# Gated state-space layer, causal 16-head attention and top-two expert feed-forward network

A Trainium2 kernel in raw Bass, and a series of changes to it. Each change is traced through the code, then its result is given.

Five engine programs run in one block, and hand-placed semaphores order every exchange between them. The state-space and attention phases walk over pairs of batch rows through `pairs`, with buffers that alternate by `p` and `j`, and end in `hand_over`, where each engine drains and waits for a count of 5. The expert weights are then transposed by the tensor engine into `bank[1]` to `bank[3]`, copied out by the scalar engine, and for the gate and up weights the vector engine subtracts that copy to form a low part. The router picks two experts per token in `route`, Pool scatters the rows into `slots`, a tile loop runs the experts, `finish` adds the results to `x_nat`, and the scalar engine's `norm` normalises them.

## The inputs

The reference program's inputs, by name, type and shape:

~~~text
x: float32 [32, 128, 128]
ctx_1024: float32 [32, 128, 128]
L0_attn_W_in: float32 [128, 642]
L0_attn_conv_w: float32 [4, 1, 384]
L0_attn_conv_b: float32 [384]
L0_attn_dt_bias: float32 [2]
L0_attn_A_log: float32 [2]
L0_attn_D: float32 [2]
L0_attn_norm_scale: float32 [256]
L0_attn_W_out: float32 [256, 128]
L0_xattn_wq: float32 [128, 128]
L0_xattn_wk: float32 [128, 128]
L0_xattn_wv: float32 [128, 128]
L0_xattn_wo: float32 [128, 128]
L0_ffn_router_w: float32 [8, 128]
L0_ffn_gate_w: float32 [8, 512, 128]
L0_ffn_up_w: float32 [8, 512, 128]
L0_ffn_down_w: float32 [8, 128, 512]
~~~

## The kernel

This version passes the check below. Parts that the changes do not touch are left out, as marked.

~~~python
from contextlib import ExitStack
import concourse.bass as bass
from concourse import mybir
F32 = mybir.dt.float32
F32R = mybir.dt.float32r
BF16 = mybir.dt.bfloat16
I32 = mybir.dt.int32
ALU = mybir.AluOpType
ACT = mybir.ActivationFunctionType
AX_X = mybir.AxisListType.X
P = 128
EPS = 1e-5
NEG = -30000.0
def build(nc, t, out):
    NB, S, D = t["x"].shape
    DI = t["L0_attn_W_out"].shape[0]
    NH = t["L0_attn_D"].shape[0]
    TAPS, _, CC = t["L0_attn_conv_w"].shape
    NS = (CC - DI) // 2
    NPAIR = NB // 2
    assert (S, D, DI, NH, TAPS, NS) == (P, P, 2 * P, 2, 4, 64)
    ZX = DI
    DTC = DI + CC
# ... lines 24 to 26 left out
    with ExitStack() as ctx:
        own = [ctx]
        def sb(name, shape, dt=F32):
            return own[-1].enter_context(nc.sbuf_tensor(name, shape, dt))
        def sem(name):
            return ctx.enter_context(nc.semaphore(name))
        def sem2(name):
            return [sem(name + "0"), sem(name + "1")]
        bank = [ctx.enter_context(nc.psum_tensor(f"bank{i}", [P, 512], F32)) for i in range(8)]
        ident = sb("ident", [P, P])
        x_nat = sb("x_nat", [P, NB, D])
        minus_half = sb("minus_half", [P, 2])
        eps_pool = sb("eps_pool", [P, 2])
        spare_pool = sb("spare_pool", [1, 1])
        spare_dve = sb("spare_dve", [1, 1])
        xr = [[sb(f"xr{p}{j}", [P, D]) for j in range(2)] for p in range(2)]
        stats = [[sb(f"stats{p}{j}", [P, 6]) for j in range(2)] for p in range(2)]
        mv = [sb(f"mv{p}", [P, 2, 2]) for p in range(2)]
        v_eps = [sb(f"v_eps{p}", [P, 2]) for p in range(2)]
        r_ln = [sb(f"r_ln{p}", [P, 2]) for p in range(2)]
        early = ExitStack()
# ... lines 48 to 94 left out
        HEADS, HD, HG = 16, 8, 4
        NPART = 3
        KROWS = NPART * NPART * HD
# ... lines 98 to 105 left out
        a_T = [sb(f"a_T{p}", [P, 2, 2 * S]) for p in range(2)]
        qk_part = [sb(f"qk_part{p}", [P, NPART, 2, 2 * S], BF16) for p in range(2)]
        qk_rest = sb("qk_rest", [P, 2, 2 * S])
        stack = [[sb(f"stack{p}{s_}", [KROWS, HEADS, 2 * S], BF16) for s_ in range(2)] for p in range(2)]
        v_pad = [[sb(f"v_pad{p}{j}", [P, HEADS, 32]) for j in range(2)] for p in range(2)]
        mx = [sb(f"mx{j}", [P, HEADS]) for j in range(2)]
        nm_part = [sb(f"nm_part{j}", [P, P // HEADS, HEADS], BF16) for j in range(2)]
        nm_rest = [sb(f"nm_rest{j}", [P, HEADS]) for j in range(2)]
        nm_T = [sb(f"nm_T{j}", [NPART * HEADS, P], BF16) for j in range(2)]
        pT = [sb(f"pT{j}", [P, HG, HG * P]) for j in range(2)]
        att = [sb(f"att{j}", [P, HG * P]) for j in range(2)]
        inv = [sb(f"inv{j}", [P, HG * P]) for j in range(2)]
        scr = [nc.dram_tensor(f"scr{p}", (HEADS, 5, HD, 2, 2 * S), BF16, kind="Internal").ap() for p in range(2)]
        early.close()
        own.pop()
        NE = t["L0_ffn_gate_w"].shape[0]
        F = t["L0_ffn_gate_w"].shape[1]
        FC = F // P
        TOPK = 2
        TOKENS = NB * S
        NTILE = TOKENS * TOPK // P + NE
        CAP = TOKENS + P
        PAD_ROW = NE * CAP
        WIDE = D + 2
        slots = nc.dram_tensor("slots", (PAD_ROW + P, WIDE), F32, kind="Internal").ap()
        parts = nc.dram_tensor("parts", (TOKENS * TOPK + 2 * P, D), F32, kind="Internal").ap()
# ... lines 132 to 181 left out
        NG = NB // 4
# ... lines 183 to 220 left out
        tr_ps, aT_r, qk_ps, qa_r, q_st, v_ps, v_r = (sem(n) for n in ("tr_ps", "aT_r", "qk_ps", "qa_r", "q_split", "v_ps", "v_r"))
        scr_w, st_ld = sem2("scratch_written"), sem2("stack_loaded")
        s_ps, red = sem2("s_ps"), sem("red")
        nm_s, nmT_ps, nmT_r = sem("nm_split"), sem("nmT_ps"), sem("nmT_r")
        t_ps, p_r, pv_ps, att_r = sem("t_ps"), sem("p_r"), sem("pv_ps"), sem("att_r")
        z2_ps, lnz, inv_r, an_r, o2_ps, o2_r = (sem(n) for n in ("z2_ps", "lnz", "inv_r", "an_r", "o2_ps", "o2_r"))
        spare_w = sem("spare_written")
        early_done = sem("early_phases_done")
        c3, rw_ld, rw_t, rw_r = sem("consts3"), sem("rw_loaded"), sem("rw_turned"), sem("rw_ready")
        pad_w, pad_d = sem("pad_row_written"), sem("pad_rows_placed")
        row_c, r_tr, r_T, r_lg = sem("row_copied"), sem("r_tr"), sem("r_T"), sem("r_logits")
        rt, r_ex, r_cnt, r_slot, sc_d = sem("rt_chain"), sem("r_ex"), sem("r_cnt"), sem("r_slot"), sem2("scattered")
        tab = sem("table_chain")
        wn_ld = [sem(f"wn_ld{k}") for k in range(3)]
        wn_tr, wn_hi, wn_lo = sem("wn_tr"), sem("wn_hi"), sem("wn_lo")
        xs_ld = sem2("xs_loaded")
        m_tr, m_hi, m_lo, m_g, m_u = (sem(n) for n in ("m_tr", "m_hi", "m_lo", "m_g", "m_u"))
        m_sg, m_hid, m_ht, m_hT, m_o, m_y, m_ix = (sem(n) for n in ("m_sg", "m_hid", "m_ht", "m_hT", "m_o", "m_y", "m_ix"))
        p_sc = sem2("parts_scattered")
        f_ld = sem2("f_loaded")
        f_c, f_v, f_rr, f_bb, f_n, f_w = sem("f_chain"), sem("f_v"), sem("f_rr"), sem("f_bb"), sem("f_n"), sem2("f_written")
        block = ctx.enter_context(nc.Block())
        def hand_over(eng):
            eng.drain().then_inc(early_done, 1)
            eng.wait_ge(early_done, 5)
        NW = 9
        def wait(eng, s, v):
            if not isinstance(v, int) or v > 0:
                eng.wait_ge(s, v)
        def wait_apart(eng, s, v, written=0):
            eng.wait_ge(s, v)
            if eng is nc.gpsimd:
                wait(eng, spare_w, written)
                nc.gpsimd.tensor_tensor(spare_pool[:, :], minus_half[0:1, 0:1], minus_half[0:1, 0:1], ALU.add).then_inc(spare_w, 1)
            else:
                nc.vector.memset(spare_dve[:, :], 0.0)
        def pairs(eng, body):
            with eng.Fori(0, NPAIR // 2 - 1) as i:
                body(i * 2, 0, True, True, i)
                body(i * 2 + 1, 1, True, True, i)
            body(NPAIR - 2, 0, True, False, NPAIR // 2 - 1)
            body(NPAIR - 1, 1, False, False, NPAIR // 2 - 1)
        @block.sync
        def _(sp):
# ... lines 265 to 267 left out
            sp.dma_start(cw[:, :, :].rearrange("p k c -> p (k c)"),
                         t["L0_attn_conv_w"].rearrange("k a c -> a (k c)").to_broadcast([P, TAPS * CC])).then_inc(s_w, 16)
            sp.dma_start(cb[:, :], t["L0_attn_conv_b"][None, :].to_broadcast([3, CC])).then_inc(s_w, 16)
            sp.dma_start(w_out[:, :, :], t["L0_attn_W_out"].rearrange("(h p) e -> p h e", p=P)).then_inc(s_w, 16)
            with nc.allow_non_contiguous_dma(reason="256 scales, once"):
                sp.dma_start(nscale[:, :], t["L0_attn_norm_scale"].rearrange("(h p) -> p h", p=P)).then_inc(s_w, 16)
            for dst, name in ((a_log, "A_log"), (dt_bias, "dt_bias"), (d_skip, "D")):
                sp.dma_start(dst[:, :], t["L0_attn_" + name][None, :].to_broadcast([P, NH])).then_inc(s_w, 16)
            for g in range(2, NB // 4):
                sp.dma_start(x_nat[:, 4 * g:4 * g + 4, :], x_rows[:, 4 * g:4 * g + 4, :]).then_inc(s_xl[g], 16)
# ... lines 278 to 307 left out
            def body(n, p, nxt, nxt2, turn):
                if nxt:
                    restack(n + 1, 1 - p, turn + p)
                if nxt2:
                    load_a(n + 2, p)
# ... lines 313 to 338 left out
            def load_tile(i, q):
                at = sp.value_load(tile_row[0:1, bass.ds(i, 1)], min_val=0, max_val=PAD_ROW)
                sp.dma_start(xs_in[q][:, :], slots[bass.ds(at, P), :]).then_inc(xs_ld[q], 16)
# ... lines 342 to 350 left out
            def load_y(g, q):
                for k in range(TOPK):
                    sp.dma_start(y_in[q][:, k, :, :], by_token[:, k, bass.ds(g * 4, 4), :]).then_inc(f_ld[q], 16)
            def store(g, q):
                sp.wait_ge(f_n, g + 1)
                sp.dma_start(out_rows[:, bass.ds(g * 4, 4), :], f_o[q][:, :, :]).then_inc(f_w[q], 16)
# ... lines 357 to 367 left out
        def _(pool):
            def const(tile, fills, value):
                if const.n:
                    pool.wait_ge(s_pool, const.n)
                nc.gpsimd.memset(tile, value).then_inc(s_pool, 1)
                for op, base, pattern, cm, fill in fills:
                    const.n += 1
                    pool.wait_ge(s_pool, const.n)
                    nc.gpsimd.affine_select(out=tile, in_=tile, compare_op=op, fill=fill, base=base,
                                            pattern=pattern, channel_multiplier=cm).then_inc(s_pool, 1)
                const.n += 1
# ... lines 379 to 384 left out
            const(ones_f[:, :], [], 1.0)
            const(half_ones[:, :], [], 1.0)
            for p in range(2):
                const(xh[p][:, :, :].bitcast(F32), [], 0.0)
                const(xl[p][:, :, :].bitcast(F32), [], 0.0)
            const(minus_half[:, :], [], -0.5)
            const(eps_pool[:, :], [], EPS)
            for j in range(2):
                const(nm_part[j][:, :, :], [], 0.0)
            for q in range(HG):
                const(sel_sum[:, 32 * q:32 * q + 32], [(ALU.not_equal, -(32 * q + HD), [[0, 32]], 1, 1.0)], 0.0)
            const(sel_max[:, :, :], [(ALU.not_equal, -HEADS * i, [[-1, HEADS], [0, P]], 1, 1.0) for i in range(NPART)], 0.0)
            const(mask_q[:, :, :], [(ALU.is_gt, 0, [[0, HG], [1, P]], -1, 0.0)], NEG)
            const(mask_k[:, :, :], [(ALU.is_gt, 0, [[0, HG], [-1, P]], 1, 0.0)], NEG)
            const(wo_pad[:, :, :], [], 0.0)
# ... lines 400 to 404 left out
            def ua_step(n, j):
                wait(pool, sg_ps[j], n)
                nc.gpsimd.tensor_tensor(ua[j][:, :, :], upto[:, :, :],
                                        dt_a[:, bass.ds(n * 2 + j, 1), :].rearrange("p b h -> p (b h)")[:, :, None].to_broadcast([P, NH, S]),
                                        ALU.mult).then_inc(ua_r[j], 1)
            def skip_step(n, j):
                pool.wait_ge(w_raw[j], n + 1)
                nc.gpsimd.tensor_tensor(w_sb[j][:, :, :], w_sb[j][:, :, :], d_diag[:, :, :],
                                        ALU.add).then_inc(w_r[j], 1)
            pool.wait_ge(s_dt, 4)
            pool.wait_ge(s_prep, PREP)
            for j in range(2):
                ua_step(0, j)
            def rms_step(n, p):
                pool.wait_ge(o_ev[1], n + 1)
                nc.gpsimd.tensor_tensor(r_gate[p][:, :], ss_eps[p][:, :], minus_half[:, :], ALU.pow).then_inc(rg_r, 1)
            def ln_rstd(n, p, base):
                pool.wait_ge(ln_v, (n + base) * 2 + 2)
                nc.gpsimd.tensor_tensor(v_eps[p][:, :], mv[p][:, :, 1], eps_pool[:, :], ALU.add).then_inc(ln_e, 1)
                pool.wait_ge(ln_e, n + base + 1)
                nc.gpsimd.tensor_tensor(r_ln[p][:, :], v_eps[p][:, :], minus_half[:, :], ALU.pow).then_inc(ln_r, 1)
            def body(n, p, nxt, nxt2, turn):
                for j in range(2):
                    if nxt:
                        ua_step(n + 1, j)
                    skip_step(n, j)
                rms_step(n, p)
                ln_rstd(n, p, 0)
            pairs(pool, body)
            def body(n, p, nxt, nxt2, turn):
                ln_rstd(n, p, NPAIR)
            pairs(pool, body)
            hand_over(pool)
            made = [0]
            def const3(ins):
                made[0] += 1
                ins.then_inc(c3, 1)
            def sel3(tile, op, base_, pattern, fill):
                pool.wait_ge(c3, made[0])
                const3(nc.gpsimd.affine_select(out=tile, in_=tile, compare_op=op, fill=fill, base=base_, pattern=pattern,
                                               channel_multiplier=-1))
# ... lines 446 to 454 left out
            const3(nc.gpsimd.iota(tile_no[:, :], pattern=[[1, NTILE]], base=0, channel_multiplier=0, allow_small_or_imprecise_dtypes=True))
            const3(nc.gpsimd.memset(minus_half4[:, :], -0.5))
            assert made[0] == C3N
            def scatter(n, p, j, k):
                if j == 0 and k == 0:
                    pool.wait_ge(r_slot, n + 1)
                    wait_apart(pool, row_c, n + 1, n)
                nc.gpsimd.indirect_dma_start(out=slots, out_offset=bass.IndirectOffsetOnAxis(ap=slot_i[p][:, 2 * j + k:2 * j + k + 1], axis=0),
                                             in_=row[p][k][:, j, :], in_offset=None).then_inc(sc_d[p], 16)
            def body(n, p, nxt, nxt2, turn):
                for j in range(2):
                    for k in range(TOPK):
                        scatter(n, p, j, k)
            pairs(pool, body)
            with pool.Fori(0, NTILE // 2) as i:
                for q in range(2):
                    wait_apart(pool, m_y, i * 2 + q + 1, i * 2 + q + NPAIR)
                    nc.gpsimd.indirect_dma_start(out=parts, out_offset=bass.IndirectOffsetOnAxis(ap=part_i[q][:, 0:1], axis=0),
                                                 in_=y_out[q][:, :], in_offset=None).then_inc(p_sc[q], 16)
            with pool.Fori(0, NG // 2) as i:
                for q in range(2):
                    pool.wait_ge(f_v, i * 2 + q + 1)
                    nc.gpsimd.tensor_tensor(f_r[q][:, :], f_ve[q][:, :], minus_half4[:, :], ALU.pow).then_inc(f_rr, 1)
        def dt_products(pe, g):
            pe.wait_ge(s_xT, g + 1)
# ... lines 480 to 484 left out
        def _(pe):
# ... lines 486 to 564 left out
            def body(n, p, nxt, nxt2, turn):
                seg(n, p, 0)
                if nxt:
                    front_bc(n + 1, 1 - p)
                seg(n, p, 1)
                if nxt:
                    front_z(n + 1, 1 - p)
                yy(n, p, 0)
                if nxt:
                    front_x(n + 1, 1 - p, 0)
                yy(n, p, 1)
                oo(n, p, 0)
                if nxt:
                    front_x(n + 1, 1 - p, 1)
                oo(n, p, 1)
# ... lines 580 to 591 left out
            def front_qk(n, p):
                pe.wait_ge(aT_r, n + 1)
                wait(pe, q_st, 3 * n)
                for a, name in ((0, "wq"), (1, "wk")):
                    last = pe.matmul(bank[1][:, a * 2 * S:(a + 1) * 2 * S], wx_T[name][:, :], a_T[p][:, a, :], start=True, stop=True)
# ... lines 597 to 601 left out
            def scores(n, p, j, g, k):
                m = n * 2 + j
                if g == 0:
                    pe.wait_ge(st_ld[p], k * 96 + 96)
                    wait(pe, nmT_r, m)
                if g >= 2:
                    pe.wait_ge(red, m * 4 + g - 1)
                elif g == 1:
                    wait(pe, red, m * 4)
                b = bank[2 + g % 2]
                pe.matmul(b[:, :], ident_bf[:, :], mask_q[:, :, :], start=True, stop=False)
                for q in range(HG):
                    h = HG * g + q
                    last = pe.matmul(b[:, q * P:(q + 1) * P], stack[p][0][:, h, j * S:(j + 1) * S], stack[p][1][:, h, j * S:(j + 1) * S],
                                     start=False, stop=(q == HG - 1))
                last.then_inc(s_ps[g % 2], 1)
            def turn_max(n, j):
                m = n * 2 + j
                pe.wait_ge(nm_s, m * 4 + 4)
                pe.transpose(bank[2][:, 0:P // 2].bitcast(BF16), nm_part[j][:, :, :].rearrange("p i h -> p (i h)"),
                             ident_bf[:, :]).then_inc(nmT_ps, 1)
            def scores_T(n, p, j, g):
                m = n * 2 + j
                if g == 0:
                    pe.wait_ge(nmT_r, m + 1)
                if g >= 2:
                    pe.wait_ge(p_r, m * 4 + g - 1)
                else:
                    wait(pe, p_r, m * 4)
                b = bank[4 + g % 2]
                pe.matmul(b[:, :], ident_bf[:, :], mask_k[:, :, :], start=True, stop=False)
                for q in range(HG):
                    h = HG * g + q
                    o = b[:, q * P:(q + 1) * P]
                    pe.matmul(o, stack[p][1][:, h, j * S:(j + 1) * S], stack[p][0][:, h, j * S:(j + 1) * S], start=False, stop=False)
                    last = pe.matmul(o, sel_max[:, h, :], nm_T[j][:, :], start=False, stop=(q == HG - 1))
                last.then_inc(t_ps, 1)
            def values(n, p, j, g):
                m = n * 2 + j
                pe.wait_ge(p_r, m * 4 + g + 1)
                if g == 0:
                    pe.wait_ge(v_r, n + 1)
                    wait(pe, att_r, m)
                for q in range(HG):
                    last = pe.matmul(bank[6][32 * q:32 * q + 32, g * P:(g + 1) * P], v_pad[p][j][:, HG * g + q, :],
# ... lines 647 to 668 left out
            def body(n, p, nxt, nxt2, turn):
                if nxt:
                    front_tr(n + 1, 1 - p, turn + p)
                for g in range(HG):
                    scores_T(n, p, 0, g)
                    if g == 0 and nxt:
                        front_qk(n + 1, 1 - p)
                        front_v(n + 1, 1 - p)
                    scores(n, p, 1, g, turn)
                    if g:
                        values(n, p, 0, g - 1)
                values(n, p, 0, 3)
                turn_max(n, 1)
                sums(n, 0)
                for g in range(HG):
                    scores_T(n, p, 1, g)
                    if g == 1:
                        out_proj(n, 0)
                    if nxt:
                        scores(n + 1, 1 - p, 0, g, turn + p)
                    if g:
                        values(n, p, 1, g - 1)
                values(n, p, 1, 3)
                if nxt:
                    turn_max(n + 1, 0)
                sums(n, 1)
                out_proj(n, 1)
            pairs(pe, body)
            pe.wait_ge(ln_d, 2 * NPAIR)
            hand_over(pe)
            pe.wait_ge(rw_ld, 16)
            pe.transpose(bank[0][:, 0:NE], rw_nat[:, :], ident[0:NE, 0:NE]).then_inc(rw_t, 1)
            with pe.Fori(0, NE) as e:
                for k in range(3):
                    pe.wait_ge(wn_ld[k], e * 16 + 16)
                    wait(pe, wn_lo, e * 3 + k - 2) if k == 2 else pe.wait_ge(wn_lo, e * 3)
                    for c in range(FC):
                        last = pe.transpose(bank[1 + k][:, c * P:(c + 1) * P], w_nat[k][:, c, :], ident[:, :])
                    last.then_inc(wn_tr, 1)
            pe.wait_ge(rw_r, 1)
            pe.wait_ge(c3, C3N)
            def body(n, p, nxt, nxt2, turn):
                pe.wait_ge(row_c, n + 1)
                for j in range(2):
                    last = pe.transpose(bank[4][:, j * P:(j + 1) * P], row[p][0][:, j, 0:D], ident[:, :])
                last.then_inc(r_tr, 1)
                pe.wait_ge(r_T, n + 1)
                for j in range(2):
                    last = pe.matmul(bank[5][:, j * NE:(j + 1) * NE], x2T[p][:, j * S:(j + 1) * S], rw_T[:, :], start=True, stop=True)
                last.then_inc(r_lg, 1)
                pe.wait_ge(rt, n * RT + 8)
                pe.matmul(bank[6][:, 0:NE], before[:, :], both[p][:, 0, :], start=True, stop=True)
                pe.matmul(bank[6][:, NE:2 * NE], before[:, :], both[p][:, 1, :], start=True, stop=False)
                pe.matmul(bank[6][:, NE:2 * NE], ones_b[:, :], both[p][:, 0, :], start=False, stop=True)
                pe.matmul(bank[6][:, 2 * NE:3 * NE], ones_b[:, :], both[p][:, 0, :], start=True, stop=False)
                pe.matmul(bank[6][:, 2 * NE:3 * NE], ones_b[:, :], both[p][:, 1, :], start=False, stop=True).then_inc(r_cnt, 1)
            pairs(pe, body)
            pe.wait_ge(tab, TABN)
            def turn_tile(i, q, turn):
                pe.wait_ge(xs_ld[q], turn * 16 + 16)
                wait(pe, m_lo, i)
                pe.transpose(bank[0][:, 0:P], xs_in[q][:, 0:D], ident[:, :]).then_inc(m_tr, 1)
            def gate_up(i, q):
                col = pe.value_load(tile_col[0:1, bass.ds(i, 1)], min_val=0, max_val=(NE - 1) * F)
                pe.wait_ge(m_lo, i + 1)
                for w, b, s_, free, in ((wg, bank[1], m_g, m_sg), (wu, bank[2], m_u, m_hid)):
                    wait(pe, free, i)
                    for z_, (xx, part) in enumerate(((xeh, 0), (xel, 0), (xeh, 1))):
                        last = pe.matmul(b[:, :], xx[q][:, :], w[part][:, bass.ds(col, F)], start=(z_ == 0), stop=(z_ == 2))
                    last.then_inc(s_, 1)
            def turn_hid(i, q):
                pe.wait_ge(m_hid, i + 1)
                wait(pe, m_hT, i)
                for c in range(FC):
                    last = pe.transpose(bank[3][:, c * P:(c + 1) * P], hid[q][:, c * P:(c + 1) * P], ident[:, :])
                last.then_inc(m_ht, 1)
            def down(i, q):
                col = pe.value_load(tile_col[0:1, bass.ds(i, 1)], min_val=0, max_val=(NE - 1) * F)
                pe.wait_ge(m_hT, i + 1)
                wait(pe, m_y, i)
                for c in range(FC):
                    last = pe.matmul(bank[4][:, 0:D], hT[q][:, c * P:(c + 1) * P], wd[:, bass.ds(col + c * P, P)],
                                     start=(c == 0), stop=(c == FC - 1))
                last.then_inc(m_o, 1)
            def tiles(eng, first, body):
                first()
                with eng.Fori(0, NTILE // 2 - 1) as i:
                    body(i * 2, 0, True, i)
                    body(i * 2 + 1, 1, True, i)
                body(NTILE - 2, 0, True, NTILE // 2 - 1)
                body(NTILE - 1, 1, False, NTILE // 2 - 1)
            def first():
                turn_tile(0, 0, 0)
                gate_up(0, 0)
            def body(i, q, nxt, turn):
                if nxt:
                    turn_tile(i + 1, 1 - q, turn + q)
                turn_hid(i, q)
                if nxt:
                    gate_up(i + 1, 1 - q)
                down(i, q)
            tiles(pe, first, body)
        @block.scalar
        def _(act):
            nc.scalar.preload_act_table_set("natural_log_exp_and_others")
            for g in range(NB // 4):
                act.wait_ge(s_xtr, g + 1)
                nc.scalar.activation(xT[:, 4 * g:4 * g + 4, :], bank[g % 2][:, :].rearrange("p (b s) -> p b s", b=4),
                                     ACT.Copy).then_inc(s_xT, 1)
            act.wait_ge(s_w, 16 * 7)
            nc.scalar.activation(a_neg[:, :], a_log[:, :], ACT.Exp).then_inc(s_aprep, 1)
            act.wait_ge(s_dt, 1)
# ... lines 781 to 790 left out
            def tanh_bc(n):
                act.wait_ge(bc_ps, n + 1)
                nc.scalar.activation(t_bc[:, :], bank[0][:, 0:2 * S], ACT.Tanh, scale=0.5).then_inc(t_bc_r, 1)
# ... lines 794 to 798 left out
            def tanh_x(n, j):
                act.wait_ge(x_ps[j], n + 1)
                nc.scalar.activation(t_x[j][:, :], bank[2 + j][:, 0:DI], ACT.Tanh, scale=0.5).then_inc(t_x_r[j], 1)
# ... lines 802 to 827 left out
            def body(n, p, nxt, nxt2, turn):
                e_step(n, 0)
                if nxt:
                    tanh_bc(n + 1)
                e_step(n, 1)
                if nxt:
                    z_copy(n + 1, 1 - p)
                sq_step(n, 0)
                if nxt:
                    tanh_x(n + 1, 0)
                    xdt_step(n + 1, 1 - p, 0)
                sq_step(n, 1)
                if nxt2:
                    hi(n + 2, p)
                if nxt:
                    tanh_x(n + 1, 1)
                    xdt_step(n + 1, 1 - p, 1)
# ... lines 845 to 849 left out
            def copy_aT(n, p):
                act.wait_ge(tr_ps, n + 1)
                nc.scalar.activation(a_T[p][:, :, :].rearrange("p a s -> p (a s)"), bank[0][:, :], ACT.Copy).then_inc(aT_r, 1)
# ... lines 853 to 867 left out
            def copy_att(n, j):
                m = n * 2 + j
                act.wait_ge(pv_ps, m + 1)
                nc.scalar.activation(att[j][:, :], bank[6][:, :], ACT.Copy).then_inc(att_r, 1)
# ... lines 872 to 880 left out
            def body(n, p, nxt, nxt2, turn):
                if nxt:
                    copy_aT(n + 1, 1 - p)
                for g in range(HG):
                    exps(n, 0, g)
                    if g == 0 and nxt:
                        first_part(n + 1, 1 - p, turn + p)
                if nxt:
                    copy_v(n + 1, 1 - p)
                copy_att(n, 0)
                invert(n, 0)
                for g in range(HG):
                    exps(n, 1, g)
                copy_att(n, 1)
                invert(n, 1)
            pairs(act, body)
            hand_over(act)
            act.wait_ge(rw_t, 1)
            nc.scalar.activation(rw_T[:, :], bank[0][:, 0:NE], ACT.Copy).then_inc(rw_r, 1)
            with act.Fori(0, NE) as e:
                for k, dst in enumerate((wg[0], wu[0], wd)):
                    act.wait_ge(wn_tr, e * 3 + k + 1)
                    nc.scalar.activation(dst[:, bass.ds(e * F, F)], bank[1 + k][:, :], ACT.Copy).then_inc(wn_hi, 1)
            act.wait_ge(c3, C3N)
            def copy_row(n, p, turn):
                if not isinstance(n, int) or n >= 2:
                    act.wait_ge(sc_d[p], turn * 64)
                for k in range(TOPK):
                    nc.scalar.activation(row[p][k][:, :, 0:D], x_nat[:, bass.ds(n * 2, 2), :], ACT.Copy)
                    last = nc.scalar.activation(row[p][k][:, :, D + 1], place[:, bass.ds(n * 2, 2), k], ACT.Copy)
                last.then_inc(row_c, 1)
            copy_row(0, 0, 0)
            def body(n, p, nxt, nxt2, turn):
                if nxt:
                    copy_row(n + 1, 1 - p, turn + p)
                act.wait_ge(r_tr, n + 1)
                nc.scalar.activation(x2T[p][:, :], bank[4][:, 0:2 * S], ACT.Copy).then_inc(r_T, 1)
                act.wait_ge(rt, n * RT + 5)
                nc.scalar.activation(ex[p][:, :, :], ex[p][:, :, :], ACT.Exp).then_inc(r_ex, 1)
            pairs(act, body)
            nc.scalar.preload_act_table_set("silu_and_others")
            def hi_tile(i, q):
                act.wait_ge(m_tr, i + 1)
                if not isinstance(i, int) or i >= 2:
                    act.wait_ge(m_u, i - 1)
                nc.scalar.activation(xeh[q][:, :], bank[0][:, 0:P], ACT.Copy).then_inc(m_hi, 1)
            def silu(i, q):
                act.wait_ge(m_g, i + 1)
                if not isinstance(i, int) or i >= 2:
                    act.wait_ge(m_hid, i - 1)
                nc.scalar.activation(sg[q][:, :], bank[1][:, :], ACT.Silu).then_inc(m_sg, 1)
            def copy_hT(i, q):
                act.wait_ge(m_ht, i + 1)
                if not isinstance(i, int) or i >= 2:
                    act.wait_ge(m_o, i - 1)
                nc.scalar.activation(hT[q][:, :], bank[3][:, :], ACT.Copy).then_inc(m_hT, 1)
            hi_tile(0, 0)
            silu(0, 0)
            hi_tile(1, 1)
            copy_hT(0, 0)
            silu(1, 1)
            with act.Fori(0, NTILE // 2 - 1) as i:
                for q in range(2):
                    hi_tile(i * 2 + 2 + q, q)
                    copy_hT(i * 2 + 1 + q, 1 - q)
                    silu(i * 2 + 2 + q, q)
            copy_hT(NTILE - 1, 1)
            def norm(g, q, turn):
                act.wait_ge(f_bb, g + 1)
                wait(act, f_w[q], turn * 16)
                for b in range(4):
                    last = nc.scalar.activation(f_o[q][:, b, :], fin[q][:, b, :], ACT.Identity, bias=f_b[q][:, b:b + 1],
                                                scale=f_r[q][:, b:b + 1])
                last.then_inc(f_n, 1)
# ... lines 955 to 960 left out
        def _(dve):
            made = [0]
            def prep(ins):
                made[0] += 1
                ins.then_inc(s_prep, 1)
                dve.wait_ge(s_prep, made[0])
            dve.wait_ge(s_w, 16 * 7)
            dve.wait_ge(s_win, 16)
            dve.wait_ge(s_pool, 10)
# ... lines 970 to 1012 left out
            def gate_x(n, j):
                dve.wait_ge(t_x_r[j], n + 1)
                wait(dve, xdt_r[j], n)
                nc.vector.scalar_tensor_tensor(out=x_s[j][:, :], in0=t_x[j][:, :], scalar=1.0, in1=bank[2 + j][:, 0:DI],
                                               op0=ALU.add, op1=ALU.mult).then_inc(x_gated[j], 1)
            def w_step(n, j):
                dve.wait_ge(e_r[j], n + 1)
                wait(dve, y_ps[j], n)
                nc.vector.scalar_tensor_tensor(out=w_sb[j][:, :, :], in0=e_sb[j][:, :, :], scalar=0.25,
                                               in1=bank[4 + j][:, None, 0:S].to_broadcast([P, NH, S]),
                                               op0=ALU.mult, op1=ALU.mult).then_inc(w_raw[j], 1)
            def y_step(n, p, j):
                dve.wait_ge(y_ps[j], n + 1)
                dve.wait_ge(z_ev, n + 1)
                wait(dve, o_ps[j], n)
                wait(dve, sq_r[j], n)
                nc.vector.tensor_tensor(y_sb[j][:, :, :], z_sb[p][:, :, j * S:(j + 1) * S],
                                        bank[6][:, 0:NH * S].rearrange("p (h s) -> p h s", h=NH), ALU.mult).then_inc(y_r[j], 1)
            def o_step(n, p, j):
                dve.wait_ge(o_ps[j], n + 1)
                nc.vector.tensor_copy(pr[p][j][:, :], bank[7][:, 0:D])
                nc.vector.tensor_scalar(ss_eps[p][:, j:j + 1], bank[7][:, D:D + 1], EPS, None, ALU.add).then_inc(o_ev[j], 1)
            def ln_stats(n, p, base):
                for j in range(2):
                    dve.wait_ge(ln_x, (n + base) * 2 + j + 1)
                    nc.vector.bn_stats(stats[p][j][:, :], xr[p][j][:, :]).then_inc(ln_s, 1)
                wait_apart(dve, ln_s, (n + base) * 2 + 2)
                for j in range(2):
                    nc.vector.bn_aggr(mv[p][:, j, :], stats[p][j][:, :]).then_inc(ln_v, 1)
            def ln_first(n, p):
                dve.wait_ge(rg_r, n + 1)
                for j in range(2):
                    nc.vector.scalar_tensor_tensor(out=xr[p][j][:, None, :], in0=pr[p][j][:, None, :], scalar=r_gate[p][:, j:j + 1],
                                                   in1=x_nat[:, bass.ds(n * 2 + j, 1), :], op0=ALU.mult, op1=ALU.add).then_inc(ln_x, 1)
                ln_stats(n, p, 0)
            def ln_norm(n, p, base):
                dve.wait_ge(ln_r, n + base + 1)
                for j in range(2):
                    last = nc.vector.tensor_scalar(x_nat[:, bass.ds(n * 2 + j, 1), :], xr[p][j][:, None, :], mv[p][:, j, 0:1],
                                                   r_ln[p][:, j:j + 1], ALU.subtract, ALU.mult)
                last.then_inc(ln_d, 1)
            dve.wait_ge(s_pool, POOLN)
            lo(0, 0)
            lo(1, 1)
# ... lines 1057 to 1059 left out
            def body(n, p, nxt, nxt2, turn):
                w_step(n, 0)
                if nxt:
                    gate_bc(n + 1, 1 - p)
                w_step(n, 1)
                y_step(n, p, 0)
                if nxt:
                    gate_x(n + 1, 0)
                y_step(n, p, 1)
                if nxt2:
                    lo(n + 2, p)
                o_step(n, p, 0)
                if nxt:
                    gate_x(n + 1, 1)
                o_step(n, p, 1)
                ln_first(n, p)
                ln_norm(n, p, 0)
# ... lines 1077 to 1110 left out
            def residual(n, p, j):
                m = n * 2 + j
                dve.wait_ge(o2_ps, m + 1)
                nc.vector.tensor_tensor(xr[p][j][:, None, :], x_nat[:, bass.ds(m, 1), :], bank[7][:, None, 0:D], ALU.add).then_inc(ln_x, 1)
            split_qk(0, 0)
            reduce_max(0, 0)
            split_max(0, 0)
            copy_nmT(0, 0)
            def body(n, p, nxt, nxt2, turn):
                if nxt:
                    split_qk(n + 1, 1 - p)
                reduce_max(n, 1)
                split_max(n, 1)
                copy_nmT(n, 1)
                normalise(n, 0)
                residual(n, p, 0)
                if nxt:
                    reduce_max(n + 1, 0)
                    split_max(n + 1, 0)
                    copy_nmT(n + 1, 0)
                normalise(n, 1)
                residual(n, p, 1)
                ln_stats(n, p, NPAIR)
                ln_norm(n, p, NPAIR)
            pairs(dve, body)
            hand_over(dve)
            with dve.Fori(0, NE) as e:
                for k, dst in enumerate((wg, wu, None)):
                    dve.wait_ge(wn_hi, e * 3 + k + 1)
                    if dst is None:
                        dve.nop().then_inc(wn_lo, 1)
                        continue
                    nc.vector.tensor_tensor(dst[1][:, bass.ds(e * F, F)], bank[1 + k][:, :],
                                            dst[0][:, bass.ds(e * F, F)].bitcast(F32), ALU.subtract).then_inc(wn_lo, 1)
            dve.wait_ge(c3, C3N)
            def route(n, p, turn):
                at = [0]
                def link(ins, apart=False):
                    at[0] += 1
                    ins.then_inc(rt, 1)
                    if apart:
                        wait_apart(dve, rt, n * RT + at[0])
                    else:
                        dve.wait_ge(rt, n * RT + at[0])
                dve.wait_ge(r_lg, n + 1)
                link(nc.vector.tensor_copy(lg[p][:, :, :], bank[5][:, 0:2 * NE].rearrange("p (b e) -> p b e", e=NE)), apart=True)
                nc.vector.max(top[p][:, 0, :], lg[p][:, 0, :])
                link(nc.vector.max(top[p][:, 1, :], lg[p][:, 1, :]), apart=True)
                nc.vector.max_index(top_i[p][:, 0, :], top[p][:, 0, :], lg[p][:, 0, :])
                link(nc.vector.max_index(top_i[p][:, 1, :], top[p][:, 1, :], lg[p][:, 1, :]))
                link(nc.vector.tensor_tensor(ex[p][:, :, 0:NE], lg[p][:, :, :], top[p][:, :, 0:1].to_broadcast([P, 2, NE]), ALU.subtract))
                link(nc.vector.tensor_tensor(ex[p][:, :, NE], top[p][:, :, 1], top[p][:, :, 0], ALU.subtract))
                link(nc.vector.tensor_copy(top_f[p][:, :, :], top_i[p][:, :, 0:TOPK]))
                link(nc.vector.tensor_tensor(hot[p][:, :, :, :].rearrange("p b k e -> p (b k) e"),
                                             top_f[p][:, :, :].rearrange("p b k -> p (b k)")[:, :, None].to_broadcast([P, 2 * TOPK, NE]),
                                             iota_e[:, None, :].to_broadcast([P, 2 * TOPK, NE]), ALU.is_equal))
                link(nc.vector.tensor_tensor(both[p][:, :, :], hot[p][:, :, 0, :], hot[p][:, :, 1, :], ALU.add))
                dve.wait_ge(r_ex, n + 1)
                link(nc.vector.tensor_reduce(esum[p][:, :], ex[p][:, :, 0:NE], AX_X, ALU.add))
                if not isinstance(n, int) or n >= 2:
                    dve.wait_ge(sc_d[p], turn * 64)
                link(nc.vector.reciprocal(row[p][0][:, :, D], esum[p][:, :]))
                link(nc.vector.tensor_tensor(row[p][1][:, :, D], row[p][0][:, :, D], ex[p][:, :, NE], ALU.mult))
                dve.wait_ge(r_cnt, n + 1)
                link(nc.vector.tensor_tensor(pos[p][:, :, :], bank[6][:, 0:2 * NE].rearrange("p (b e) -> p b e", e=NE),
                                             base[:, None, :].to_broadcast([P, 2, NE]), ALU.add))
                link(nc.vector.tensor_tensor(base[:, :], bank[6][:, 2 * NE:3 * NE], base[:, :], ALU.add))
                link(nc.vector.tensor_tensor(picked[p][:, :, :, :], hot[p][:, :, :, :],
                                             pos[p][:, :, None, :].to_broadcast([P, 2, TOPK, NE]), ALU.mult))
                link(nc.vector.tensor_reduce(slot_f[p][:, :], picked[p][:, :, :, :].rearrange("p b k e -> p (b k) e"), AX_X, ALU.add))
                nc.vector.tensor_copy(slot_i[p][:, :], slot_f[p][:, :]).then_inc(r_slot, 1)
                assert at[0] == RT, at
            pairs(dve, lambda n, p, nxt, nxt2, turn: route(n, p, turn))
            at = [0]
            def link(ins):
                at[0] += 1
                ins.then_inc(tab, 1)
                dve.wait_ge(tab, at[0])
            one = slice(0, 1)
            ROUND = float(2 ** 23)
# ... lines 1191 to 1212 left out
            def lo_tile(i, q):
                dve.wait_ge(m_hi, i + 1)
                nc.vector.tensor_tensor(xel[q][:, :], bank[0][:, 0:P], xeh[q][:, :].bitcast(F32), ALU.subtract).then_inc(m_lo, 1)
# ... lines 1216 to 1250 left out
            def finish(g, q, turn):
                FC_ = 8
                dve.wait_ge(f_ld[q], turn * 32 + 32)
                wait(dve, f_n, g - 1) if isinstance(g, int) else dve.wait_ge(f_n, g - 1)
                nc.vector.tensor_tensor(fin[q][:, :, :], y_in[q][:, 0, :, :], y_in[q][:, 1, :, :], ALU.add).then_inc(f_c, 1)
                dve.wait_ge(f_c, g * FC_ + 1)
                nc.vector.tensor_tensor(fin[q][:, :, :], fin[q][:, :, :], x_nat[:, bass.ds(g * 4, 4), :], ALU.add).then_inc(f_c, 1)
                dve.wait_ge(f_c, g * FC_ + 2)
                for b in range(4):
                    last = nc.vector.bn_stats(f_st[q][:, b, :], fin[q][:, b, :])
                last.then_inc(f_c, 1)
                wait_apart(dve, f_c, g * FC_ + 3)
                for b in range(4):
                    last = nc.vector.bn_aggr(f_mv[q][:, b, :], f_st[q][:, b, :])
                last.then_inc(f_c, 1)
                dve.wait_ge(f_c, g * FC_ + 4)
                nc.vector.tensor_scalar(f_ve[q][:, :], f_mv[q][:, :, 1], EPS, None, ALU.add).then_inc(f_v, 1)
                dve.nop().then_inc(f_c, 4)
                dve.wait_ge(f_rr, g + 1)
                nc.vector.scalar_tensor_tensor(out=f_b[q][:, :], in0=f_mv[q][:, :, 0], scalar=-1.0, in1=f_r[q][:, :],
                                               op0=ALU.mult, op1=ALU.mult).then_inc(f_bb, 1)
            for q in range(2):
                finish(q, q, 0)
            with dve.Fori(1, NG // 2) as i:
                for q in range(2):
                    finish(i * 2 + q, q, i)
POOLN = 5 * 2 + 2 + 4 + 4 + 8 + 4 + 4 + 1 + 8
PREP = 19
C3N = 11
RT = 15
TABN = 23
_INS = ["x", "ctx_1024", "L0_attn_W_in", "L0_attn_conv_w", "L0_attn_conv_b", "L0_attn_dt_bias", "L0_attn_A_log",
        "L0_attn_D", "L0_attn_norm_scale", "L0_attn_W_out", "L0_xattn_wq", "L0_xattn_wk", "L0_xattn_wv", "L0_xattn_wo",
        "L0_ffn_router_w", "L0_ffn_gate_w", "L0_ffn_up_w", "L0_ffn_down_w"]
def kernel(**inputs):
# ... lines 1286 to 1291 left out
    for name in _INS:
        a = _np.ascontiguousarray(inputs[name])
        arrays[f"in_{name}_dram"] = a
        aps[name] = nc.dram_tensor(f"in_{name}_dram", a.shape, _mybir.dt.from_np(a.dtype), kind="ExternalInput").ap()
    out = nc.dram_tensor("out_0_dram", inputs["x"].shape, _mybir.dt.float32, kind="ExternalOutput").ap()
# ... lines 1297 to 1300 left out
~~~

## The check

Each version is built for the chip and then run in the instruction-level simulator with its race detector on. The run must end, and the outputs must be finite and agree with the reference within bounds. A version can fail by a data race (a PSUM bank conflict among them), a semaphore race, a deadlock, NaN or inf, wrong values, a read of memory that it has not written, or a refusal by the build. The simulator fills memory that was never written with NaN and refuses most reads of bytes that still belong to an earlier tile.

## Change 1, to the kernel above

~~~diff
--- before.py
+++ after.py
@@ -255,7 +255,9 @@
             else:
                 nc.vector.memset(spare_dve[:, :], 0.0)
         def pairs(eng, body):
-            with eng.Fori(0, NPAIR // 2 - 1) as i:
+            body(0, 0, True, True, 0)
+            body(1, 1, True, True, 0)
+            with eng.Fori(1, NPAIR // 2 - 1) as i:
                 body(i * 2, 0, True, True, i)
                 body(i * 2 + 1, 1, True, True, i)
             body(NPAIR - 2, 0, True, False, NPAIR // 2 - 1)
@@ -701,7 +703,7 @@
             with pe.Fori(0, NE) as e:
                 for k in range(3):
                     pe.wait_ge(wn_ld[k], e * 16 + 16)
-                    wait(pe, wn_lo, e * 3 + k - 2) if k == 2 else pe.wait_ge(wn_lo, e * 3)
+                    pe.wait_ge(wn_lo, e * 3 + k + 1)
                     for c in range(FC):
                         last = pe.transpose(bank[1 + k][:, c * P:(c + 1) * P], w_nat[k][:, c, :], ident[:, :])
                     last.then_inc(wn_tr, 1)
@@ -1134,6 +1136,7 @@
                 ln_norm(n, p, NPAIR)
             pairs(dve, body)
             hand_over(dve)
+            dve.nop().then_inc(wn_lo, 3)
             with dve.Fori(0, NE) as e:
                 for k, dst in enumerate((wg, wu, None)):
                     dve.wait_ge(wn_hi, e * 3 + k + 1)
~~~

The first two bodies of `pairs` are peeled, `wn_lo` gets a head start of 3, and the tensor engine waits for `e * 3 + k + 1` before each bank. Two things are to be checked: whether each `wn_lo` count proves that the last reader of `bank[1 + k]` has finished, and whether the peeled bodies issue the waits and buffer turns of the loop's first turn.

After the head start `wn_lo` stands at 3. Expert 0 then adds three increments: the subtract that reads `bank[1]`, the subtract that reads `bank[2]`, and `dve.nop().then_inc(wn_lo, 1)` for `k == 2`. For `e` = 1 and `k` = 0 the tensor engine waits for 4, which is meant to be the first subtract. The nop, however, waits only for `wn_hi` at 3, the scalar engine's copy of `bank[3]`. The Trainium skill's PSUM page says that a nop runs on the sequencer, which waits for earlier instructions to be dispatched, not completed. It can thus lift `wn_lo` from 3 to 4 while the first subtract is still reading `bank[1]`.

The peeled calls `body(0, 0, True, True, 0)` and `body(1, 1, True, True, 0)` carry the arguments of the loop at `i` = 0. `wait` and the `n >= 2` tests omit only waits for 0 or less, which are always met, so the peeling changes nothing.

Two different vector instructions can satisfy the wait for 4, and one of them does not prove that the first subtract has finished reading `bank[1]`. Expert 1's transposes may overwrite a bank still being read, on a chip as well.

Verdict: it fails with a semaphore race.

Result: the version failed with a semaphore race.

~~~text
SemaphoreRace: PE (I-2999) waits for semaphore $219 wn_lo >= 4, which can be met by DVE (I-5201) (incremented it to 4) and also by DVE (I-5221) (incremented it to 6): on hardware the wait may pass after either.
~~~

## Change 2, to the kernel above

~~~diff
--- before.py
+++ after.py
@@ -232,7 +232,7 @@
         rt, r_ex, r_cnt, r_slot, sc_d = sem("rt_chain"), sem("r_ex"), sem("r_cnt"), sem("r_slot"), sem2("scattered")
         tab = sem("table_chain")
         wn_ld = [sem(f"wn_ld{k}") for k in range(3)]
-        wn_tr, wn_hi, wn_lo = sem("wn_tr"), sem("wn_hi"), sem("wn_lo")
+        wn_tr, wn_hi, wn_free = sem("wn_tr"), sem("wn_hi"), [sem(f"wn_free{k}") for k in range(3)]
         xs_ld = sem2("xs_loaded")
         m_tr, m_hi, m_lo, m_g, m_u = (sem(n) for n in ("m_tr", "m_hi", "m_lo", "m_g", "m_u"))
         m_sg, m_hid, m_ht, m_hT, m_o, m_y, m_ix = (sem(n) for n in ("m_sg", "m_hid", "m_ht", "m_hT", "m_o", "m_y", "m_ix"))
@@ -255,7 +255,9 @@
             else:
                 nc.vector.memset(spare_dve[:, :], 0.0)
         def pairs(eng, body):
-            with eng.Fori(0, NPAIR // 2 - 1) as i:
+            body(0, 0, True, True, 0)
+            body(1, 1, True, True, 0)
+            with eng.Fori(1, NPAIR // 2 - 1) as i:
                 body(i * 2, 0, True, True, i)
                 body(i * 2 + 1, 1, True, True, i)
             body(NPAIR - 2, 0, True, False, NPAIR // 2 - 1)
@@ -701,7 +703,7 @@
             with pe.Fori(0, NE) as e:
                 for k in range(3):
                     pe.wait_ge(wn_ld[k], e * 16 + 16)
-                    wait(pe, wn_lo, e * 3 + k - 2) if k == 2 else pe.wait_ge(wn_lo, e * 3)
+                    pe.wait_ge(wn_free[k], e + 1)
                     for c in range(FC):
                         last = pe.transpose(bank[1 + k][:, c * P:(c + 1) * P], w_nat[k][:, c, :], ident[:, :])
                     last.then_inc(wn_tr, 1)
@@ -752,7 +754,9 @@
                 last.then_inc(m_o, 1)
             def tiles(eng, first, body):
                 first()
-                with eng.Fori(0, NTILE // 2 - 1) as i:
+                body(0, 0, True, 0)
+                body(1, 1, True, 0)
+                with eng.Fori(1, NTILE // 2 - 1) as i:
                     body(i * 2, 0, True, i)
                     body(i * 2 + 1, 1, True, i)
                 body(NTILE - 2, 0, True, NTILE // 2 - 1)
@@ -897,6 +901,7 @@
             hand_over(act)
             act.wait_ge(rw_t, 1)
             nc.scalar.activation(rw_T[:, :], bank[0][:, 0:NE], ACT.Copy).then_inc(rw_r, 1)
+            act.nop().then_inc(wn_free[2], 1)
             with act.Fori(0, NE) as e:
                 for k, dst in enumerate((wg[0], wu[0], wd)):
                     act.wait_ge(wn_tr, e * 3 + k + 1)
@@ -939,11 +944,14 @@
             hi_tile(1, 1)
             copy_hT(0, 0)
             silu(1, 1)
-            with act.Fori(0, NTILE // 2 - 1) as i:
+            def turn_of_tiles(i):
                 for q in range(2):
                     hi_tile(i * 2 + 2 + q, q)
                     copy_hT(i * 2 + 1 + q, 1 - q)
                     silu(i * 2 + 2 + q, q)
+            turn_of_tiles(0)
+            with act.Fori(1, NTILE // 2 - 1) as i:
+                turn_of_tiles(i)
             copy_hT(NTILE - 1, 1)
             def norm(g, q, turn):
                 act.wait_ge(f_bb, g + 1)
@@ -1134,14 +1142,13 @@
                 ln_norm(n, p, NPAIR)
             pairs(dve, body)
             hand_over(dve)
+            for k in range(2):
+                dve.nop().then_inc(wn_free[k], 1)
             with dve.Fori(0, NE) as e:
-                for k, dst in enumerate((wg, wu, None)):
-                    dve.wait_ge(wn_hi, e * 3 + k + 1)
-                    if dst is None:
-                        dve.nop().then_inc(wn_lo, 1)
-                        continue
+                for k, dst in enumerate((wg, wu)):
+                    dve.wait_ge(wn_hi, e * 2 + k + 1)
                     nc.vector.tensor_tensor(dst[1][:, bass.ds(e * F, F)], bank[1 + k][:, :],
-                                            dst[0][:, bass.ds(e * F, F)].bitcast(F32), ALU.subtract).then_inc(wn_lo, 1)
+                                            dst[0][:, bass.ds(e * F, F)].bitcast(F32), ALU.subtract).then_inc(wn_free[k], 1)
             dve.wait_ge(c3, C3N)
             def route(n, p, turn):
                 at = [0]
~~~

`wn_lo` is replaced by three semaphores `wn_free`, the vector engine's weight loop handles two banks per expert, and the first turns of `pairs`, `tiles` and the scalar tile loop are peeled. Two things are to be checked: whether `wn_free[2]` rises once per expert after `bank[3]` is read, and whether the `wn_hi` counts `e * 2 + k + 1` match the scalar engine's increments.

`wn_free[2]` is raised by `act.nop().then_inc(wn_free[2], 1)`, once, before the loop. The scalar engine's copy of `bank[3]` still ends in `.then_inc(wn_hi, 1)`. The semaphore stays at 1, while the tensor engine needs 2 for `e` = 1, `k` = 2. That wait can never pass, which is one fault.

The scalar engine raises `wn_hi` three times per expert: 1 after `wg[0]`, 2 after `wu[0]`, 3 after `wd`. The vector engine now waits for `e * 2 + k + 1`. For expert 0 the counts 1 and 2 fit. For `e` = 1 and `k` = 0 it waits for 3, which the copy of expert 0's `wd` supplies. The subtract then reads columns `F` to `2 * F` of `wg[0]`, although the copy that writes them comes next on the scalar queue.

This read is met first. Its wait needs only expert 0's third copy, while the stuck wait lies after expert 1's transposes into two more banks, and a deadlock shows only when every engine has stopped. The vector engine reads bytes of `wg[0]` that no copy into `wg[0]` has written yet.

Verdict: it reads memory that it has not written, or goes out of bounds.

Result: the version read memory that it had not written, or went out of bounds.

~~~text
RuntimeError: Attempt to read data for sbuf tensor wg0 (id: 188) accessed memory that's potentially conflicting with
  - wconv_h (line 30, 
~~~

## Change 3, to the kernel above

~~~diff
--- before.py
+++ after.py
@@ -232,7 +232,7 @@
         rt, r_ex, r_cnt, r_slot, sc_d = sem("rt_chain"), sem("r_ex"), sem("r_cnt"), sem("r_slot"), sem2("scattered")
         tab = sem("table_chain")
         wn_ld = [sem(f"wn_ld{k}") for k in range(3)]
-        wn_tr, wn_hi, wn_lo = sem("wn_tr"), sem("wn_hi"), sem("wn_lo")
+        wn_tr, wn_hi, wn_free = sem("wn_tr"), sem("wn_hi"), [sem(f"wn_free{k}") for k in range(3)]
         xs_ld = sem2("xs_loaded")
         m_tr, m_hi, m_lo, m_g, m_u = (sem(n) for n in ("m_tr", "m_hi", "m_lo", "m_g", "m_u"))
         m_sg, m_hid, m_ht, m_hT, m_o, m_y, m_ix = (sem(n) for n in ("m_sg", "m_hid", "m_ht", "m_hT", "m_o", "m_y", "m_ix"))
@@ -255,7 +255,9 @@
             else:
                 nc.vector.memset(spare_dve[:, :], 0.0)
         def pairs(eng, body):
-            with eng.Fori(0, NPAIR // 2 - 1) as i:
+            body(0, 0, True, True, 0)
+            body(1, 1, True, True, 0)
+            with eng.Fori(1, NPAIR // 2 - 1) as i:
                 body(i * 2, 0, True, True, i)
                 body(i * 2 + 1, 1, True, True, i)
             body(NPAIR - 2, 0, True, False, NPAIR // 2 - 1)
@@ -701,7 +703,7 @@
             with pe.Fori(0, NE) as e:
                 for k in range(3):
                     pe.wait_ge(wn_ld[k], e * 16 + 16)
-                    wait(pe, wn_lo, e * 3 + k - 2) if k == 2 else pe.wait_ge(wn_lo, e * 3)
+                    pe.wait_ge(wn_free[k], e + 1)
                     for c in range(FC):
                         last = pe.transpose(bank[1 + k][:, c * P:(c + 1) * P], w_nat[k][:, c, :], ident[:, :])
                     last.then_inc(wn_tr, 1)
@@ -752,7 +754,9 @@
                 last.then_inc(m_o, 1)
             def tiles(eng, first, body):
                 first()
-                with eng.Fori(0, NTILE // 2 - 1) as i:
+                body(0, 0, True, 0)
+                body(1, 1, True, 0)
+                with eng.Fori(1, NTILE // 2 - 1) as i:
                     body(i * 2, 0, True, i)
                     body(i * 2 + 1, 1, True, i)
                 body(NTILE - 2, 0, True, NTILE // 2 - 1)
@@ -897,10 +901,11 @@
             hand_over(act)
             act.wait_ge(rw_t, 1)
             nc.scalar.activation(rw_T[:, :], bank[0][:, 0:NE], ACT.Copy).then_inc(rw_r, 1)
+            act.nop().then_inc(wn_free[2], 1)
             with act.Fori(0, NE) as e:
                 for k, dst in enumerate((wg[0], wu[0], wd)):
                     act.wait_ge(wn_tr, e * 3 + k + 1)
-                    nc.scalar.activation(dst[:, bass.ds(e * F, F)], bank[1 + k][:, :], ACT.Copy).then_inc(wn_hi, 1)
+                    nc.scalar.activation(dst[:, bass.ds(e * F, F)], bank[1 + k][:, :], ACT.Copy).then_inc(wn_hi if k < 2 else wn_free[2], 1)
             act.wait_ge(c3, C3N)
             def copy_row(n, p, turn):
                 if not isinstance(n, int) or n >= 2:
@@ -939,11 +944,14 @@
             hi_tile(1, 1)
             copy_hT(0, 0)
             silu(1, 1)
-            with act.Fori(0, NTILE // 2 - 1) as i:
+            def turn_of_tiles(i):
                 for q in range(2):
                     hi_tile(i * 2 + 2 + q, q)
                     copy_hT(i * 2 + 1 + q, 1 - q)
                     silu(i * 2 + 2 + q, q)
+            turn_of_tiles(0)
+            with act.Fori(1, NTILE // 2 - 1) as i:
+                turn_of_tiles(i)
             copy_hT(NTILE - 1, 1)
             def norm(g, q, turn):
                 act.wait_ge(f_bb, g + 1)
@@ -1134,14 +1142,13 @@
                 ln_norm(n, p, NPAIR)
             pairs(dve, body)
             hand_over(dve)
+            for k in range(2):
+                dve.nop().then_inc(wn_free[k], 1)
             with dve.Fori(0, NE) as e:
-                for k, dst in enumerate((wg, wu, None)):
-                    dve.wait_ge(wn_hi, e * 3 + k + 1)
-                    if dst is None:
-                        dve.nop().then_inc(wn_lo, 1)
-                        continue
+                for k, dst in enumerate((wg, wu)):
+                    dve.wait_ge(wn_hi, e * 2 + k + 1)
                     nc.vector.tensor_tensor(dst[1][:, bass.ds(e * F, F)], bank[1 + k][:, :],
-                                            dst[0][:, bass.ds(e * F, F)].bitcast(F32), ALU.subtract).then_inc(wn_lo, 1)
+                                            dst[0][:, bass.ds(e * F, F)].bitcast(F32), ALU.subtract).then_inc(wn_free[k], 1)
             dve.wait_ge(c3, C3N)
             def route(n, p, turn):
                 at = [0]
~~~

`wn_lo` gives way to one `wn_free` per bank, raised by that bank's last reader, `wn_hi` counts two copies per expert, and the first loop turns are peeled. Two things are to be checked: whether each `wn_free[k]` reaches `e + 1` exactly when `bank[1 + k]` is free for expert `e`, and whether the peeled turns keep every wait and buffer index of the loop.

`bank[1]` and `bank[2]` are read by the scalar engine's copy and then by the vector engine's subtract, which waits for `wn_hi` and ends in `.then_inc(wn_free[k], 1)`. `wn_hi` now rises only for `k < 2`, to `2e + 1` and `2e + 2`, the counts in `e * 2 + k + 1`. `bank[3]` has the scalar copy as its reader, and that copy raises `wn_free[2]`. Each semaphore starts with one nop after `hand_over`, so it stands at 1 for expert 0 and reaches `e + 1` only when the reader for expert `e - 1` completes. No nop shares a count with a reader. The last `wd` copy precedes the `row_c` increments on the scalar FIFO, and the tensor engine waits for those before `down`.

The peeled calls pass 0 and 1 with turn 0, as `i` = 0 did. `turn_of_tiles(0)` issues `hi_tile(2, 0)`, `copy_hT(1, 1)`, `silu(2, 0)`, then `hi_tile(3, 1)`, `copy_hT(2, 0)`, `silu(3, 1)`. The waits that integers below 2 or equal to 0 omit were waits for 0 or less, so nothing is lost.

Verdict: it passes the check.

Result: the version passed the check.
